# A change to a kernel

A Trainium2 kernel in Tile for eight cores. Each change is traced through the code before it is run; then its result is given, and at the end why.

## The inputs

From the reference program:

~~~python
kernel_name = 'mk_cond_resid_d2_seqx_r4_3ade89'
~~~

The reference program's inputs, by name, type and shape, before any split over the cores:

~~~text
x: bfloat16 [128, 64, 1024]
cond_128: bfloat16 [128, 128]
fside_S_0: bfloat16 [64]
L0_cond_weight: bfloat16 [64, 16, 9]
L0_cond_c_weight: bfloat16 [64, 128]
L1_cond_W0: bfloat16 [128, 128]
L1_cond_b0: bfloat16 [128]
L1_cond_W1: bfloat16 [128, 128]
L1_cond_b1: bfloat16 [128]
L1_cond_W2: bfloat16 [128, 8]
L1_cond_b2: bfloat16 [8]
L1_cond_weight: bfloat16 [8, 64, 64, 1]
L1_cond_bias_k: bfloat16 [8, 64]
~~~

## The kernel

This version passes the check below.

~~~python
import numpy as np
from concourse import mybir, bass
from concourse.libnrt import PhysicalAddress, get_dma_mask_from_physical, logical_to_physical_core_id
BF = mybir.dt.bfloat16
F32 = mybir.dt.float32
ALU = mybir.AluOpType
ACTF = mybir.ActivationFunctionType
NP = 8
GROUPS = [(0, 1), (1, 2), (2, 4), (4, 6), (6, 8)]
def input_shard_spec():
    m = ("core_a", "core_b", "hbm")
    return {"x": (m, None, None), "cond_128": (m, None)}
def _phys(lg, arm):
    return logical_to_physical_core_id(lg, arm.node_id_4, trn_type="TRN2")
def _nbits(m):
    return bin(m).count("1")
def _store_order():
    items = []
    for i in range(NP):
        t = 8.0 + 2.9 * i
        items.append((t, 0, i))
        for r in range(1, 4):
            items.append((t + 2.5, r, i))
        for r in range(4, 8):
            items.append((max(t + 3.0, 8.0 + 2.0 + 5.0 * (i + 1)), r, i))
    return [(r, i) for _, r, i in sorted(items)]
def kernel(tc, ins, outs):
    nc = tc.nc
    out = outs[0]
    x = ins["x"]
    with (
        tc.sbuf_pool(name="const", bufs=1) as cp,
        tc.sbuf_pool(name="work", bufs=3) as wp,
        tc.psum_pool(name="pprep", bufs=2) as pprep,
        tc.psum_pool(name="pconv", bufs=4) as pconv,
        tc.psum_pool(name="pout", bufs=2) as pout,
    ):
        recv = [cp.tile([128, 7, 1024], BF, name=f"recv{i}") for i in range(NP)]
        res = [cp.tile([128, 1024], BF, name=f"res{i}") for i in range(NP)]
        xg = [cp.tile([128, 2 * (b - a), 1032], BF, name=f"xg{a}") for a, b in GROUPS]
        xt = [xg[g][:, 2 * (i - a) : 2 * (i - a) + 2] for i in range(NP) for g, (a, b) in enumerate(GROUPS) if a <= i < b]
        with tc.manual_schedule():
            _compute(tc, nc, ins, x, cp, wp, pprep, pconv, pout, res, xg, xt)
        pid = nc.sync.partition_id()
        with tc.collective(replica_groups=[list(range(8))], shared_outs=[r[:] for r in recv], sems=2 * NP) as cc:
            for arm in tc.SwitchCoreId([mybir.EngineType.Pool]):
                lgc = arm.logical
                r = lgc % 8
                dst = _phys(lgc - r, arm)
                pa = PhysicalAddress.from_phys(dst)
                if r != 0:
                    mask = get_dma_mask_from_physical(arm.pa.phys, dst)
                    for i in range(NP):
                        cc.remote_dma(
                            recv[i][:, r - 1], res[i][:], remote_sem=cc.sems[2 * i + (r >= 4)], pid=pa.pnc,
                            routing_id=pa.rid, dma_engine_mask=mask,
                        )
                else:
                    cc.wait_entry_barrier(synchronizes=[q[:] for q in recv])
                    for i in range(NP):
                        for cls, rr in ((0, range(1, 4)), (1, range(4, 8))):
                            n = sum(_nbits(get_dma_mask_from_physical(_phys(lgc + q, arm), arm.pa.phys)) for q in rr)
                            cc.wait_inc(cc.sems[2 * i + cls], n, acquire=[recv[i][:, rr[0] - 1 : rr[-1]]])
        with tc.If(pid == 0):
            for r, i in _store_order():
                b = (r * NP + i) * 2
                src = res[i][:] if r == 0 else recv[i][:, r - 1]
                dst = out[b : b + 2].rearrange("b c l -> (b c) l")
                cuts = (0, 512, 1024) if r == 0 and i == 0 else (0, 1024)
                for u, v in zip(cuts, cuts[1:]):
                    nc.sync.dma_start(out=dst[:, u:v], in_=src[:, u:v])
def _compute(tc, nc, ins, x, cp, wp, pprep, pconv, pout, res, xg, xt):
    c_sb = cp.tile([16, 128], BF, name="c_sb")
    nc.sync.dma_start(out=c_sb[:], in_=ins["cond_128"][:, :])
    w0 = cp.tile([128, 128], BF, name="w0")
    nc.sync.dma_start(out=w0[:], in_=ins["L1_cond_W0"][:, :])
    bc = cp.tile([128, 3], BF, name="bc")
    rows = cp.tile([1, 8], BF, name="rows")
    b2r = rows[:]
    nc.sync.dma_start(out=bc[:, 0:1], in_=ins["L1_cond_b0"][:].unsqueeze(1))
    w1 = cp.tile([128, 128], BF, name="w1")
    nc.sync.dma_start(out=w1[:], in_=ins["L1_cond_W1"][:, :])
    nc.sync.dma_start(out=bc[:, 1:2], in_=ins["L1_cond_b1"][:].unsqueeze(1))
    w2 = cp.tile([128, 8], BF, name="w2")
    nc.sync.dma_start(out=w2[:], in_=ins["L1_cond_W2"][:, :])
    def load_x(g, eng=nc.sync):
        a, b = GROUPS[g]
        eng.dma_start(out=xg[g][0:64, :, 4:1028], in_=x[2 * a : 2 * b].rearrange("b c l -> c b l"))
    load_x(0)
    warm = cp.tile([128, 128], BF, name="warm")
    nc.vector.memset(warm[:], 0.0)
    dmy = cp.tile([1, 8], F32, name="dmy")
    nc.vector.memset(dmy[:], 0.0)
    dmy2 = cp.tile([1, 8], F32, name="dmy2")
    nc.scalar.activation(dmy2[:], dmy[:], ACTF.Gelu)
    ones = cp.tile([1, 16], BF, name="ones")
    nc.vector.memset(ones[:], 1.0)
    half = cp.tile([16, 8], F32, name="half")
    nc.vector.memset(half[:], 0.5)
    ident = cp.tile([128, 128], BF, name="ident")
    nc.gpsimd.memset(ident[:], 0.0)
    nc.gpsimd.affine_select(
        out=ident[:], in_=ident[:], pattern=[[-1, 128]], compare_op=ALU.not_equal, fill=1.0, base=0, channel_multiplier=1
    )
    nc.gpsimd.dma_start(out=b2r, in_=ins["L1_cond_b2"][:].unsqueeze(0))
    wc = cp.tile([64, 144], BF, name="wc")
    nc.gpsimd.dma_start(out=wc[:], in_=ins["L0_cond_weight"][:, :, :].rearrange("o c k -> o (c k)"))
    cw = cp.tile([64, 128], BF, name="cw")
    nc.sync.dma_start(out=cw[:], in_=ins["L0_cond_c_weight"][:, :])
    wk = cp.tile([128, 4, 64], BF, name="wk")
    nc.sync.dma_start(
        out=wk[:].rearrange("p a i -> p (a i)"),
        in_=ins["L1_cond_weight"][:, :, :, :].rearrange("k (oh ol) i u -> (k oh) (ol i u)", ol=4),
    )
    load_x(1)
    bkl = cp.tile([128, 4], BF, name="bkl")
    for s in range(2):
        nc.gpsimd.dma_start(out=bc[64 * s : 64 * s + 64, 2:3], in_=ins["fside_S_0"][:].unsqueeze(1))
    nc.gpsimd.dma_start(out=bkl[:], in_=ins["L1_cond_bias_k"][:, :].rearrange("k (oh ol) -> (k oh) ol", ol=4))
    load_x(2)
    load_x(3)
    for g in range(len(GROUPS)):
        nc.vector.memset(xg[g][:, :, 0:4], 0.0)
        nc.vector.memset(xg[g][:, :, 1028:1032], 0.0)
    at = cp.tile([128, NP, 128], BF, name="at")
    nc.vector.memset(at[:], 0.0)
    gm = cp.tile([64, 4], BF, name="gm")
    m16 = cp.tile([128, 16], BF, name="m16")
    idh = cp.tile([128, 64], F32, name="idh")
    with nc.allow_low_precision("sums of zeros and a single one"):
        nc.vector.tensor_reduce(
            gm[:], ident[0:64, 0:64].rearrange("p (r c) -> p r c", r=4), axis=mybir.AxisListType.X, op=ALU.add
        )
        nc.vector.tensor_reduce(m16[:], ident[:].rearrange("p (k o) -> p o k", o=16), axis=mybir.AxisListType.X, op=ALU.add)
    nc.vector.tensor_tensor(idh[:], ident[:, 0:64], ident[:, 64:128], op=ALU.add)
    wcm = cp.tile([64, 10, 4, 16], BF, name="wcm")
    nc.vector.memset(wcm[:, 9], 0.0)
    def shift(i, eng, u=0, v=1031, ss=slice(0, 2)):
        eng.tensor_copy(xt[i][64:128, ss, u:v], xt[i][0:64, ss, u + 1 : v + 1])
    def ps(shape):
        return pprep.tile(shape, F32, tag="prep", name="prep")
    mm = nc.tensor.matmul
    wps = pconv.tile([128, 512], F32, name="cps")
    def warmup(n):
        for _ in range(n):
            mm(wps[:, 0:128], lhsT=warm[:], rhs=warm[:], start=True, stop=True)
    cT_p = ps([128, 16])
    cT = cp.tile([128, 16], BF, name="cT")
    h_p = ps([128, 16])
    h1 = cp.tile([128, 16], BF, name="h1")
    h2_p = ps([128, 16])
    h2 = cp.tile([128, 16], BF, name="h2")
    lg = ps([16, 8])
    def make_wcm(eng, r):
        n = r.stop - r.start
        eng.tensor_tensor(
            wcm[:, 0:9, r].rearrange("p k r c -> p r c k"),
            wc[:].rearrange("p (c k) -> p c k", k=9).unsqueeze(1).to_broadcast([64, n, 16, 9]),
            gm[:, r].unsqueeze(2).unsqueeze(3).to_broadcast([64, n, 16, 9]),
            op=ALU.mult,
        )
    warmup(15)
    mm(cT_p[:], lhsT=c_sb[:], rhs=ident[0:16, 0:16], start=True, stop=True)
    nc.vector.tensor_copy(cT[:], cT_p[:])
    warmup(4)
    mm(h_p[:], lhsT=w0[:], rhs=cT[:], start=True, stop=True)
    nc.scalar.activation(h1[:], h_p[:], ACTF.Gelu, bias=bc[:, 0:1])
    warmup(6)
    mm(h2_p[:], lhsT=w1[:], rhs=h1[:], start=True, stop=True)
    nc.scalar.activation(h2[:], h2_p[:], ACTF.Gelu, bias=bc[:, 1:2])
    warmup(5)
    mm(lg[:], lhsT=h2[:], rhs=w2[:], start=True, stop=False)
    mm(lg[:], lhsT=ones[:], rhs=b2r, start=False, stop=True)
    warmup(9)
    nm = cp.tile([16, 1], F32, name="nm")
    d = cp.tile([16, 8], F32, name="d")
    nc.vector.tensor_tensor_reduce(d[:], lg[:], half[:], 1.0, -3.0e38, op0=ALU.mult, op1=ALU.max, accum_out=nm[:])
    t = cp.tile([16, 8], F32, name="t")
    nc.scalar.activation(t[:], lg[:], ACTF.Tanh, bias=nm[:], scale=-0.5)
    make_wcm(nc.gpsimd, slice(3, 4))
    make_wcm(nc.vector, slice(0, 3))
    lw_p = ps([128, 5, 64])
    for a in range(5):
        mm(
            lw_p[:, a], lhsT=wcm[:, 2 * a : 2 * a + 2].rearrange("p k r c -> p (k r c)"), rhs=ident[0:64, 0:64], start=True,
            stop=(a != 2),
        )
        if a == 2:
            mm(lw_p[:, a], lhsT=ident[0:64, :], rhs=ident[0:64, 0:64], start=False, stop=True)
    lw = cp.tile([128, 5, 64], BF, name="lw")
    nc.scalar.copy(lw[:], lw_p[:])
    den = cp.tile([16, 8], F32, name="den")
    nc.vector.tensor_scalar(den[:], t[:], 1.0, None, op0=ALU.add)
    rden = cp.tile([16, 8], F32, name="rden")
    nc.vector.reciprocal(rden[:], den[:])
    shift(0, nc.gpsimd, 0, 520, slice(1, 2))
    shift(0, nc.vector, 0, 520, slice(0, 1))
    num = cp.tile([16, 8], F32, name="num")
    se = cp.tile([16, 1], F32, name="se")
    nc.vector.scalar_tensor_tensor(num[:], t[:], 1.0, rden[:], op0=ALU.subtract, op1=ALU.mult, accum_out=se[:])
    rse = cp.tile([16, 1], F32, name="rse")
    nc.vector.reciprocal(rse[:], se[:])
    attr = cp.tile([16, 8, 16], BF, name="attr")
    nc.vector.tensor_scalar(attr[:], num[:].unsqueeze(2).to_broadcast([16, 8, 16]), rse[:], None, op0=ALU.mult)
    shift(0, nc.vector, 520, 1031)
    bkx = cp.tile([128, 16, 4], BF, name="bkx")
    nc.gpsimd.tensor_tensor(
        bkx[:], m16[:].unsqueeze(2).to_broadcast([128, 16, 4]), bkl[:].unsqueeze(1).to_broadcast([128, 16, 4]), op=ALU.mult
    )
    shift(1, nc.gpsimd)
    load_x(4, nc.gpsimd)
    ys = [None] * NP
    def evac(eng, o, p, b):
        if eng == "a":
            nc.scalar.activation(o, p, ACTF.Identity, bias=b)
        else:
            nc.vector.tensor_scalar(o, p, b, None, op0=ALU.add)
    cpss = {}
    def conv_mm(i, u, v, taps=range(5)):
        if (i, u) not in cpss:
            cpss[i, u] = pconv.tile([128, 512], F32, name="cps")
        cps = cpss[i, u]
        for a in taps:
            for s in range(2):
                mm(
                    cps[64 * s : 64 * s + 64, 0 : v - u], lhsT=lw[:, a], rhs=xt[i][:, s, u + 2 * a : v + 2 * a],
                    start=(a == 0), stop=(a == 4),
                )
    def conv_out(i, u, v, eng):
        if ys[i] is None:
            ys[i] = wp.tile([128, 1024], BF, name="y")
        evac(eng, ys[i][:, u:v], cpss[i, u][:, 0 : v - u], bias[:, i : i + 1])
    def stage2(i, u, v, eng):
        ops_ = pout.tile([128, 512], F32, name="ops")
        mm(ops_[:, 0 : v - u], lhsT=at[:, i], rhs=ys[i][:, u:v], start=True, stop=True)
        evac(eng, res[i][:, u:v], ops_[:, 0 : v - u], aggb[:, i : i + 1])
    cw_p = ps([128, 64])
    mm(cw_p[:], lhsT=cw[:], rhs=ident[0:64, 0:64], start=True, stop=True)
    cwT = cp.tile([128, 64], BF, name="cwT")
    nc.scalar.copy(cwT[:], cw_p[:])
    warmup(8)
    aT_p = ps([128, 16])
    mm(aT_p[:], lhsT=attr[:].rearrange("p k o -> p (k o)"), rhs=ident[0:16, 0:16], start=True, stop=True)
    R = cp.tile([128, 16, 16], BF, name="R")
    nc.vector.tensor_tensor(
        R[:], aT_p[:].unsqueeze(1).to_broadcast([128, 16, 16]), m16[:].unsqueeze(2).to_broadcast([128, 16, 16]), op=ALU.mult
    )
    conv_mm(0, 0, 256, (0, 1, 2))
    bi_p = ps([128, 8])
    cTs = cT[:].rearrange("p (a s) -> p s a", s=2)
    for s in range(2):
        mm(bi_p[64 * s : 64 * s + 64], lhsT=cwT[:], rhs=cTs[:, s], start=True, stop=True)
    bias = cp.tile([128, 8], F32, name="bias")
    nc.scalar.activation(bias[:], bi_p[:], ACTF.Identity, bias=bc[:, 2:3])
    conv_mm(0, 0, 256, (3, 4))
    conv_out(0, 0, 256, "a")
    attT = cp.tile([128, 16], BF, name="attT")
    nc.scalar.copy(attT[:], aT_p[:])
    conv_mm(0, 256, 512)
    conv_out(0, 256, 512, "a")
    Rs = R[:].rearrange("p o (a s) -> p s o a", s=2)
    ag_p = ps([128, 4, 16, 8])
    for ol in range(4):
        for s in range(2):
            mm(ag_p[64 * s : 64 * s + 64, ol], lhsT=wk[:, ol], rhs=Rs[:, s], start=True, stop=True)
    ab_p = ps([128, 8])
    aTs = attT[:].rearrange("p (a s) -> p s a", s=2)
    for s in range(2):
        mm(ab_p[64 * s : 64 * s + 64], lhsT=bkx[:].rearrange("p a b -> p (a b)"), rhs=aTs[:, s], start=True, stop=True)
    aggb = cp.tile([128, 8], F32, name="aggb")
    def make_at(i):
        for s in range(2):
            q = slice(64 * s, 64 * s + 64)
            nc.vector.tensor_tensor(
                at[q, i, q].rearrange("p (h l) -> p l h", l=4), ag_p[q, :, :, i], idh[q].rearrange("p (h l) -> p l h", l=4), op=ALU.add
            )
    make_at(0)
    nc.scalar.copy(aggb[:], ab_p[:])
    conv_mm(0, 512, 768)
    stage2(0, 0, 256, "a")
    stage2(0, 256, 512, "v")
    conv_out(0, 512, 768, "v")
    conv_mm(0, 768, 1024)
    conv_out(0, 768, 1024, "a")
    make_at(1)
    conv_mm(1, 0, 512, (0, 1))
    stage2(0, 512, 768, "a")
    stage2(0, 768, 1024, "v")
    conv_mm(1, 0, 512, (2, 3, 4))
    conv_out(1, 0, 512, "a")
    for i in range(1, NP):
        conv_mm(i, 512, 1024)
        conv_out(i, 512, 1024, "v")
        stage2(i, 0, 512, "a")
        if i + 1 < NP:
            shift(i + 1, nc.vector)
            make_at(i + 1)
            conv_mm(i + 1, 0, 512)
            conv_out(i + 1, 0, 512, "a")
        stage2(i, 512, 1024, "v")
~~~

## The check

Each version is built for the chip and then run in the instruction-level simulator with its race detector on. The run must end, and the outputs must be finite and agree with the reference within bounds. A version can fail by a data race, a semaphore race, a deadlock, NaN or inf, wrong values, a read of memory that it has not written, or a refusal by the build. The simulator fills memory that was never written with NaN and refuses most reads of bytes that still belong to an earlier tile. Tile gives a tile its slot at its first write; tiles of one tag take their slots in the order in which the code first writes them, while other ready work may be reordered; a deadlock over slots is found when the kernel is built.

## Change 1, to the kernel above

~~~diff
--- before.py
+++ after.py
@@ -14,16 +14,19 @@
     return logical_to_physical_core_id(lg, arm.node_id_4, trn_type="TRN2")
 def _nbits(m):
     return bin(m).count("1")
+PIECES = [(0, 0, 512), (0, 512, 1024)] + [(i, 0, 1024) for i in range(1, NP)]
 def _store_order():
     items = []
-    for i in range(NP):
-        t = 8.0 + 2.9 * i
-        items.append((t, 0, i))
+    link = 0.0
+    for k, (i, u, v) in enumerate(PIECES):
+        t = 9.5 if k == 0 else 10.5 + 2.9 * i
+        items.append((t, 0, k))
         for r in range(1, 4):
-            items.append((t + 2.5, r, i))
+            items.append((t + 3.2, r, k))
+        link = max(link, t + 0.6) + 4.85 * (v - u) / 1024
         for r in range(4, 8):
-            items.append((max(t + 3.0, 8.0 + 2.0 + 5.0 * (i + 1)), r, i))
-    return [(r, i) for _, r, i in sorted(items)]
+            items.append((link + 2.0, r, k))
+    return [(r, k) for _, r, k in sorted(items)]
 def kernel(tc, ins, outs):
     nc = tc.nc
     out = outs[0]
@@ -42,7 +45,7 @@
         with tc.manual_schedule():
             _compute(tc, nc, ins, x, cp, wp, pprep, pconv, pout, res, xg, xt)
         pid = nc.sync.partition_id()
-        with tc.collective(replica_groups=[list(range(8))], shared_outs=[r[:] for r in recv], sems=2 * NP) as cc:
+        with tc.collective(replica_groups=[list(range(8))], shared_outs=[r[:] for r in recv], sems=2 * len(PIECES)) as cc:
             for arm in tc.SwitchCoreId([mybir.EngineType.Pool]):
                 lgc = arm.logical
                 r = lgc % 8
@@ -50,25 +53,23 @@
                 pa = PhysicalAddress.from_phys(dst)
                 if r != 0:
                     mask = get_dma_mask_from_physical(arm.pa.phys, dst)
-                    for i in range(NP):
+                    for k, (i, u, v) in enumerate(PIECES):
                         cc.remote_dma(
-                            recv[i][:, r - 1], res[i][:], remote_sem=cc.sems[2 * i + (r >= 4)], pid=pa.pnc,
+                            recv[i][:, r - 1, u:v], res[i][:, u:v], remote_sem=cc.sems[2 * k + (r >= 4)], pid=pa.pnc,
                             routing_id=pa.rid, dma_engine_mask=mask,
                         )
                 else:
                     cc.wait_entry_barrier(synchronizes=[q[:] for q in recv])
-                    for i in range(NP):
+                    for k, (i, u, v) in enumerate(PIECES):
                         for cls, rr in ((0, range(1, 4)), (1, range(4, 8))):
                             n = sum(_nbits(get_dma_mask_from_physical(_phys(lgc + q, arm), arm.pa.phys)) for q in rr)
-                            cc.wait_inc(cc.sems[2 * i + cls], n, acquire=[recv[i][:, rr[0] - 1 : rr[-1]]])
+                            cc.wait_inc(cc.sems[2 * k + cls], n, acquire=[recv[i][:, rr[0] - 1 : rr[-1], u:v]])
         with tc.If(pid == 0):
-            for r, i in _store_order():
+            for r, k in _store_order():
+                i, u, v = PIECES[k]
                 b = (r * NP + i) * 2
-                src = res[i][:] if r == 0 else recv[i][:, r - 1]
-                dst = out[b : b + 2].rearrange("b c l -> (b c) l")
-                cuts = (0, 512, 1024) if r == 0 and i == 0 else (0, 1024)
-                for u, v in zip(cuts, cuts[1:]):
-                    nc.sync.dma_start(out=dst[:, u:v], in_=src[:, u:v])
+                src = res[i][:, u:v] if r == 0 else recv[i][:, r - 1, u:v]
+                nc.sync.dma_start(out=out[b : b + 2].rearrange("b c l -> (b c) l")[:, u:v], in_=src)
 def _compute(tc, nc, ins, x, cp, wp, pprep, pconv, pout, res, xg, xt):
     c_sb = cp.tile([16, 128], BF, name="c_sb")
     nc.sync.dma_start(out=c_sb[:], in_=ins["cond_128"][:, :])
@@ -133,8 +134,8 @@
         )
         nc.vector.tensor_reduce(m16[:], ident[:].rearrange("p (k o) -> p o k", o=16), axis=mybir.AxisListType.X, op=ALU.add)
     nc.vector.tensor_tensor(idh[:], ident[:, 0:64], ident[:, 64:128], op=ALU.add)
-    wcm = cp.tile([64, 10, 4, 16], BF, name="wcm")
-    nc.vector.memset(wcm[:, 9], 0.0)
+    wcm = cp.tile([128, 10, 4, 16], BF, name="wcm")
+    nc.vector.memset(wcm[0:64, 9], 0.0)
     def shift(i, eng, u=0, v=1031, ss=slice(0, 2)):
         eng.tensor_copy(xt[i][64:128, ss, u:v], xt[i][0:64, ss, u + 1 : v + 1])
     def ps(shape):
@@ -154,7 +155,7 @@
     def make_wcm(eng, r):
         n = r.stop - r.start
         eng.tensor_tensor(
-            wcm[:, 0:9, r].rearrange("p k r c -> p r c k"),
+            wcm[0:64, 0:9, r].rearrange("p k r c -> p r c k"),
             wc[:].rearrange("p (c k) -> p c k", k=9).unsqueeze(1).to_broadcast([64, n, 16, 9]),
             gm[:, r].unsqueeze(2).unsqueeze(3).to_broadcast([64, n, 16, 9]),
             op=ALU.mult,
@@ -182,7 +183,7 @@
     lw_p = ps([128, 5, 64])
     for a in range(5):
         mm(
-            lw_p[:, a], lhsT=wcm[:, 2 * a : 2 * a + 2].rearrange("p k r c -> p (k r c)"), rhs=ident[0:64, 0:64], start=True,
+            lw_p[:, a], lhsT=wcm[0:64, 2 * a : 2 * a + 2].rearrange("p k r c -> p (k r c)"), rhs=ident[0:64, 0:64], start=True,
             stop=(a != 2),
         )
         if a == 2:
@@ -208,7 +209,6 @@
         bkx[:], m16[:].unsqueeze(2).to_broadcast([128, 16, 4]), bkl[:].unsqueeze(1).to_broadcast([128, 16, 4]), op=ALU.mult
     )
     shift(1, nc.gpsimd)
-    load_x(4, nc.gpsimd)
     ys = [None] * NP
     def evac(eng, o, p, b):
         if eng == "a":
@@ -223,13 +223,32 @@
         for a in taps:
             for s in range(2):
                 mm(
-                    cps[64 * s : 64 * s + 64, 0 : v - u], lhsT=lw[:, a], rhs=xt[i][:, s, u + 2 * a : v + 2 * a],
+                    cps[64 * s : 64 * s + 64, 0 : v - u], lhsT=lw[:, a] if i == 0 else lwf[i][:, a, 64 * s : 64 * s + 64], rhs=xt[i][:, s, u + 2 * a : v + 2 * a],
                     start=(a == 0), stop=(a == 4),
                 )
     def conv_out(i, u, v, eng):
-        if ys[i] is None:
-            ys[i] = wp.tile([128, 1024], BF, name="y")
-        evac(eng, ys[i][:, u:v], cpss[i, u][:, 0 : v - u], bias[:, i : i + 1])
+        if i == 0:
+            if ys[i] is None:
+                ys[i] = wp.tile([128, 1024], BF, name="y")
+            evac(eng, ys[i][:, u:v], cpss[i, u][:, 0 : v - u], bias[:, i : i + 1])
+        else:
+            evac(eng, res[i][:, u:v], cpss[i, u][:, 0 : v - u], bias2[:, i : i + 1])
+    lwf = {}
+    bias2 = cp.tile([128, 8], F32, name="bias2")
+    def fold_mm(i):
+        f1 = ps([128, 4, 128])
+        for a in range(4):
+            mm(f1[:, a], lhsT=wcm[:, 2 * a : 2 * a + 2].rearrange("p k r c -> p (k r c)"), rhs=at[:, i], start=True, stop=True)
+        f2 = ps([128, 129])
+        mm(f2[:, 0:128], lhsT=wcm[:, 8:10].rearrange("p k r c -> p (k r c)"), rhs=at[:, i], start=True, stop=True)
+        mm(f2[:, 128:129], lhsT=at[:, i], rhs=biasb[:, i : i + 1], start=True, stop=True)
+        lwf[i] = wp.tile([128, 5, 128], BF, name="lwf")
+        return f1, f2
+    def fold_out(i, f):
+        f1, f2 = f
+        nc.scalar.copy(lwf[i][:, 0:4], f1[:])
+        nc.vector.tensor_copy(lwf[i][:, 4], f2[:, 0:128])
+        nc.vector.tensor_scalar(bias2[:, i : i + 1], f2[:, 128:129], aggb[:, i : i + 1], None, op0=ALU.add)
     def stage2(i, u, v, eng):
         ops_ = pout.tile([128, 512], F32, name="ops")
         mm(ops_[:, 0 : v - u], lhsT=at[:, i], rhs=ys[i][:, u:v], start=True, stop=True)
@@ -252,6 +271,12 @@
         mm(bi_p[64 * s : 64 * s + 64], lhsT=cwT[:], rhs=cTs[:, s], start=True, stop=True)
     bias = cp.tile([128, 8], F32, name="bias")
     nc.scalar.activation(bias[:], bi_p[:], ACTF.Identity, bias=bc[:, 2:3])
+    biasb = cp.tile([128, 8], BF, name="biasb")
+    nc.gpsimd.tensor_copy(biasb[:], bias[:])
+    nc.vector.tensor_tensor(
+        wcm[0:64, 4].rearrange("p r c -> p (r c)"), wcm[0:64, 4].rearrange("p r c -> p (r c)"), ident[0:64, 0:64], op=ALU.add
+    )
+    nc.vector.tensor_copy(wcm[64:128], wcm[0:64])
     conv_mm(0, 0, 256, (3, 4))
     conv_out(0, 0, 256, "a")
     attT = cp.tile([128, 16], BF, name="attT")
@@ -276,25 +301,27 @@
             )
     make_at(0)
     nc.scalar.copy(aggb[:], ab_p[:])
+    make_at(1)
     conv_mm(0, 512, 768)
     stage2(0, 0, 256, "a")
     stage2(0, 256, 512, "v")
     conv_out(0, 512, 768, "v")
+    f = fold_mm(1)
     conv_mm(0, 768, 1024)
     conv_out(0, 768, 1024, "a")
-    make_at(1)
-    conv_mm(1, 0, 512, (0, 1))
+    fold_out(1, f)
     stage2(0, 512, 768, "a")
     stage2(0, 768, 1024, "v")
-    conv_mm(1, 0, 512, (2, 3, 4))
-    conv_out(1, 0, 512, "a")
+    load_x(4, nc.scalar)
     for i in range(1, NP):
+        if i + 1 < NP:
+            make_at(i + 1)
+        conv_mm(i, 0, 512)
+        if i + 1 < NP:
+            f = fold_mm(i + 1)
         conv_mm(i, 512, 1024)
+        if i + 1 < NP:
+            fold_out(i + 1, f)
+            shift(i + 1, nc.vector)
+        conv_out(i, 0, 512, "a")
         conv_out(i, 512, 1024, "v")
-        stage2(i, 0, 512, "a")
-        if i + 1 < NP:
-            shift(i + 1, nc.vector)
-            make_at(i + 1)
-            conv_mm(i + 1, 0, 512)
-            conv_out(i + 1, 0, 512, "a")
-        stage2(i, 512, 1024, "v")
~~~

### Trace

**Step 1. The hunks, in order.**
- `PIECES` has 9 entries. Tile 0 is cut at column 512, and `_store_order` now yields (r, k).
- `sems=2 * len(PIECES)` gives 18, where there were 16.
- `remote_dma`, `wait_inc` and the stores now slice `u:v`, and `remote_dma` and `wait_inc` use semaphore 2k or 2k+1.
- `wcm` grows from 64 to 128 partitions. `memset`, `make_wcm` and the `lw_p` matmuls are narrowed to `0:64`.
- `load_x(4, nc.gpsimd)` is removed and `load_x(4, nc.scalar)` comes later.
- `conv_mm` and `conv_out` get a separate path for i > 0, through `lwf`, `bias2` and `res`.
- `fold_mm` and `fold_out` are new. They take two PSUM tiles per i through `ps`, tag `prep`, and an `lwf` tile from `wp`.
- `biasb`, the in-place identity add to `wcm[0:64, 4]` and the copy to `wcm[64:128]` are new.
- The schedule is rewritten: `make_at(1)` earlier, folds interleaved, `stage2` kept only for tile 0.

**Step 2. Do the pieces and semaphores pair up?** k=0 is (0,0,512) with semaphores 0 and 1. k=1 is (0,512,1024) with 2 and 3. k=5 is (4,0,1024) with 10 and 11. k=8 is (7,0,1024) with 16 and 17, the last of 18. Sender and receiver both use `2 * k` plus the class of r. Ranks 1 to 3 write `recv[i][:, 0:3]`, and ranks 4 to 7 write `3:7`. The `acquire` slices carry the same rows and `u:v`. Each semaphore has one wait, with the mask bits summed over its own class, so no other piece can meet it.

**Step 3. Do the stores cover the output?** For each k, r runs over 0, 1 to 3 and 4 to 7, giving 72 items. Pieces 0 and 1 together cover columns 0 to 1024 of tile 0, and the others cover whole tiles. The times only set the order. Row `b` is unchanged.

**Step 4. Is the fold algebra right?** The old path gives `at^T (conv + bias) + aggb`. `f1[:, a]` contracts over 128 partitions p: `wcm[p, krc] * at[p, j]`. `at` is zero off its two 64-blocks by `nc.vector.memset(at[:], 0.0)`, so each half of j takes only its own copy of the weights. The residual identity, formerly added at a=2 to rows 0 to 63, is tap k=4, which is where `ident[0:64, 0:64]` is added. Tap 9 is zero in rows 0 to 63 and `wcm[64:128]` copies that. `bias2` is `at^T biasb + aggb`. Values agree up to bf16 rounding.

**Step 5. Are the new operands legal and written first?** The identity add has two SBUF inputs, both starting at partition 0. The copy into partitions 64 to 127 has one input. `gpsimd.tensor_copy(biasb, bias)` touches SBUF only. In `fold_out`, the VectorE instructions each read one tensor from PSUM, with `aggb` as a pointer scalar. The earlier `lw_p` matmuls read `wcm` before the add in code order, and Tile tracks that hazard. `load_x(4)` precedes `shift(6)`, which is at i=5.

**Step 6. Do f1 and f2 fit their banks?** `f1` is 4 × 128 × 4 = 2048 bytes, exactly one bank. `f2` is 516 bytes in another. The two `start=True` matmuls of `f2` use disjoint columns and nothing accumulates afterwards; the Trainium skill's PSUM page says such a flag clears bits, not data. PSUM pools hold 2 + 4 + 2 = 8 banks, so `pprep` has exactly two slots.

**Step 7. Who holds the two `prep` slots when the folds start?** The order of `ps` tiles is cT_p, h_p, h2_p, lg, lw_p, cw_p, aT_p, bi_p, ag_p, ab_p, then f1 and f2 of `fold_mm(1)`. Before the change ag_p and ab_p were the last two, so their lifetimes cost nothing. `ab_p` is last read by `nc.scalar.copy(aggb[:], ab_p[:])`, ahead of the fold. `ag_p` is read by `make_at(i)`:

`at[q, i, q]..., ag_p[q, :, :, i], idh[q]...`

`make_at(0)` and `make_at(1)` precede `fold_mm(1)`, but `make_at(2)` through `make_at(7)` are in the loop. A release depends on every accessor, so `ag_p` keeps its slot until `make_at(7)`, in trip i=6.

**Step 8. Can f1 and f2 both be placed?** With `ag_p` in one slot, f1 can take only the one freed by `ab_p`. f2's first write then needs either f1's or ag_p's slot.
- f1 is released after `nc.scalar.copy(lwf[i][:, 0:4], f1[:])` in `fold_out(1, f)`. On ScalarE's in-order queue this comes after `conv_out(0, 768, 1024, "a")`.
- That evacuation needs `conv_mm(0, 768, 1024)`, which on TensorE follows the f2 matmuls.
- The f2 matmuls need the slot. The cycle closes: f2, f1's release, `conv_out`, `conv_mm`, f2.
- The other exit, ag_p's release, needs `make_at(7)`, which on VectorE follows `fold_out(1)`'s copy of f2.

If slots rotate instead, f1 itself takes ag_p's slot and waits for `make_at(7)`, which lies behind the `fold_out` that reads f1.

**Step 9. Can reordering undo it?** `_compute` runs under `tc.manual_schedule()`, whose name and hand-placed `warmup` calls indicate that the written order is kept. Its body is not printed. If ready work moved freely, the scalar copy of f1 could run early and f2 reuse the slot; that is the remaining doubt.

**Step 10. Other places.** `wp` gains three `lwf` slots of 1280 bytes, and `lwf[i]` is done with two trips before reuse. `pconv` keeps four slots, two per trip.

**Step 11. Weighing.** Numerics, semaphores and operand rules close. The fault met first is three live tiles, `ag_p`, `f1` and `f2`, in two `prep` slots, whose releases lie behind the waiting write. The forecast is a slot deadlock reported at build, at f2 of `fold_mm(1)`.

Verdict before the run: it deadlocks (chance of passing: 9 in 100).

### Result

The version deadlocked.

~~~text
concourse.bass_interp.DeadlockException: Deadlock detected!
Tile prep_376 (needed by I-377, InstMatmult from kernel.py::243) is waiting for a slot of tag 'prep' (without tag= or offset=, a tile's tag is its name) of pool 'pprep' (bufs=2); all of that tag's slots are held by prep_335, prep_371.
If the tiles on a line above must be live at the same time, raise bufs= for their tag or give some of them another tag.
Core 0, ins I-378, InstMatmult from kernel.py::244 deadlocked waiting for instruction I-377, InstMatmult from kernel.py::243 to start in instruction I-378
Core 0, ins I-381, InstMatmult from kernel.py::225 deadlocked waiting for instruction I-378, InstMatmult from kernel.py::244 to start in instruction I-381
Core 0, ins I-382, InstMatmult from kernel.py::225 deadlocked waiting for instruction I-381, InstMatmult from kernel.py::225 to start in instruction I-382
Core 0, ins I-383, InstMatmult from kernel.py::225 deadlocked waiting for instruction I-382, InstMatmult from kernel.py::225 to start in instruction I-383
Core 0, ins I-386, InstMatmult from kernel.py::225 deadlocked waiting for instruction I-385, InstMatmult from kernels/tile_own_b
~~~

## Trying a fix

Step 8 found it. By the numbering, prep_335 is `ag_p`, prep_371 `f1` and prep_376 `f2`, stuck at I-377; I-381 is the following `conv_mm`. One cure is for one long-lived tile to leave `prep`. `ag_p` fits `ops`, since only tile 0 still calls `stage2`, leaving one slot for it.

~~~diff
--- before.py
+++ after.py
@@ -285,5 +285,5 @@
     conv_out(0, 256, 512, "a")
     Rs = R[:].rearrange("p o (a s) -> p s o a", s=2)
-    ag_p = ps([128, 4, 16, 8])
+    ag_p = pout.tile([128, 4, 16, 8], F32, tag="ops", name="ops")
     for ol in range(4):
         for s in range(2):
~~~

With `ag_p` outside `prep`, `f1` and `f2` have both slots, and each `fold_out` precedes the next `fold_mm`. `ag_p` fills one 2048-byte bank, so PSUM stays at 8 banks. The four `stage2` tiles must now take turns in one slot; each evacuation stands ahead of the next matmul that needs it, with no cycle back. The folded values and the 18 semaphores have not been run past this deadlock, which is the main remaining risk. Chance of passing: 88 in 100.

The patched version passed the check.

The run confirms that two `prep` slots suffice for `f1` and `f2` once `ag_p` is elsewhere, and that the folded values and the 18 semaphores hold; the patched version was not run on a chip. The patch cures the fault for the check. It gives up the overlap of a second `ops` slot: the four `stage2` tiles share one, since `ag_p` keeps the other until `make_at(7)`.

## Why change 1 failed

The rule comes from the message: tiles that are live together need as many slots in their tag. In the passing kernel `ag_p` used the same tag and was read just as late, but `ab_p` was the last `prep` tile, so nothing later needed `ag_p`'s slot. The eight PSUM banks were already shared out, so the slot had to come from another pool.

On a chip. The build stops while the instructions are being ordered, so no program exists and nothing reaches a chip.

The trace in hindsight. Step 8's first case decided it, on the lifetimes of step 7. Its rotating-slot alternative is not what happened: `f2`, not `f1`, waits. The numbers recount: 72 stores, 516 and 2048 bytes, 1280 bytes per `lwf`, eight banks. Step 9 rested on the unprinted body of `tc.manual_schedule()`; the chain in the message agrees with a kept order. The pass of the patched version bears out that steps 2 to 6 hid no second fault that the check finds.

To carry over. When a change takes new PSUM tiles from a tag whose earlier tile is still read in a later loop, count the tiles live together against `bufs`, and follow each release through the queues to see whether it lies behind the waiting write.
